# Reallocation of the PSUM banks (one accumulator for the attention values, four rotating work banks) with a regenerated job schedule

A Trainium2 kernel in raw Bass, reviewed for correctness before it was run.

## The reference

~~~python
import numpy as np
import jax
import jax.numpy as jnp
def _softmax(x, axis=-1):
    return jax.nn.softmax(x, axis=axis)
def _gelu(x):
    return jax.nn.gelu(x, approximate=True)
def _silu(x):
    return jax.nn.silu(x)
def _sigmoid(x):
    return jax.nn.sigmoid(x)
def _layernorm(x, axis=-1, eps=1e-05):
    m = jnp.mean(x, axis=axis, keepdims=True)
    v = jnp.var(x, axis=axis, keepdims=True)
    return (x - m) / jnp.sqrt(v + eps)
def _scatter_add(tgt, idx, src, axis=0):
    return tgt.at[idx].add(src)
def _segment_sum(src, seg, n):
    return jax.ops.segment_sum(src, seg, n)
kernel_name = 'mk_recurrent_d1_jaxref_r8_f07194'
def setup_inputs(seed: int=0):
    np.random.seed(seed)
    _w = jnp.asarray
    def _L0_attn_setup():
        import jax, jax.numpy as jnp
        import numpy as np
        key = jax.random.key(seed)
        ks = jax.random.split(key, 5)
        B, S, D = (1, 512, 256)
        H, Dh = (16, 128)
        scale = 1.0 / np.sqrt(D).astype(np.float32)
        return {'x': jax.random.normal(ks[0], (B, S, D), dtype=jnp.float32), 'W_K': jax.random.normal(ks[1], (H, Dh, D), dtype=jnp.float32) * scale, 'W_Q': jax.random.normal(ks[2], (H, Dh, D), dtype=jnp.float32) * scale, 'W_V': jax.random.normal(ks[3], (H, Dh, D), dtype=jnp.float32) * scale, 'W_O': jax.random.normal(ks[4], (D, H * Dh), dtype=jnp.float32) * scale}
    _L0_attn_in = _L0_attn_setup()
    def _L0_ffn_setup():
        import jax, jax.numpy as jnp
        import numpy as np
        B_, S, D = (4, 512, 256)
        OUT = 256
        E, R = (8, 16)
        ALPHA = 32.0
        SCALING = ALPHA / R
        key = jax.random.key(seed)
        ks = jax.random.split(key, 6)
        x = jax.random.normal(ks[0], (B_, S, D), dtype=jnp.float32)
        W_base = jax.random.normal(ks[1], (OUT, D), dtype=jnp.float32) * D ** (-0.5)
        b_base = jax.random.normal(ks[2], (OUT,), dtype=jnp.float32) * 0.01
        router_W = jax.random.normal(ks[3], (E, D), dtype=jnp.float32) * D ** (-0.5)
        A = jax.random.normal(ks[4], (E, R, D), dtype=jnp.float32) * D ** (-0.5)
        Bw = jax.random.normal(ks[5], (E, OUT, R), dtype=jnp.float32) * 0.02
        return {'x': x, 'W_base': W_base, 'b_base': b_base, 'router_W': router_W, 'A': A, 'Bw': Bw}
    _L0_ffn_in = _L0_ffn_setup()
    _d = {'L0_attn_x': _L0_attn_in['x'], 'L0_attn_W_K': _L0_attn_in['W_K'], 'L0_attn_W_Q': _L0_attn_in['W_Q'], 'L0_attn_W_V': _L0_attn_in['W_V'], 'L0_attn_W_O': _L0_attn_in['W_O'], 'L0_ffn_W_base': _L0_ffn_in['W_base'], 'L0_ffn_b_base': _L0_ffn_in['b_base'], 'L0_ffn_router_W': _L0_ffn_in['router_W'], 'L0_ffn_A': _L0_ffn_in['A'], 'L0_ffn_Bw': _L0_ffn_in['Bw']}
    _x0 = _d['L0_attn_x']
    _d['L0_attn_x'] = jax.random.normal(jax.random.fold_in(jax.random.key(seed), 1), (1, 2048, 256), dtype=_x0.dtype)
    del _x0
    return _d
def reference(L0_attn_x, L0_attn_W_K, L0_attn_W_Q, L0_attn_W_V, L0_attn_W_O, L0_ffn_W_base, L0_ffn_b_base, L0_ffn_router_W, L0_ffn_A, L0_ffn_Bw):
    def _L0_attn_ref(x, W_K, W_Q, W_V, W_O):
        import jax, jax.numpy as jnp
        import numpy as np
        b, pos, d_model = x.shape
        d_head = W_K.shape[1]
        k = jnp.einsum('ihd,bpd->biph', W_K, x)
        q = jnp.einsum('ihd,bpd->biph', W_Q, x)
        v = jnp.einsum('ihd,bpd->biph', W_V, x)
        scores = jnp.einsum('biph,biqh->biqp', k, q)
        mask = jnp.tril(jnp.ones((pos, pos), dtype=x.dtype))
        masked = scores * mask - jnp.float32(10000000000.0) * (1.0 - mask)
        attn = jax.nn.softmax(masked / jnp.sqrt(jnp.float32(d_head)), axis=-1)
        z = jnp.einsum('biqp,biph->biqh', attn, v)
        z_flat = jnp.transpose(z, (0, 2, 1, 3)).reshape(b, pos, -1)
        out = jnp.einsum('df,bqf->bqd', W_O, z_flat)
        return out
    def _L0_ffn_ref(x, W_base, b_base, router_W, A, Bw):
        import jax, jax.numpy as jnp
        import numpy as np
        B_, S, D = (4, 512, 256)
        OUT = 256
        E, R = (8, 16)
        ALPHA = 32.0
        SCALING = ALPHA / R
        base_out = jnp.einsum('bsd,od->bso', x, W_base) + b_base
        logits = jnp.einsum('bsd,ed->bse', jax.lax.stop_gradient(x), router_W)
        routing_probs = jax.nn.softmax(logits, axis=-1)
        expert_idx = jnp.argmax(routing_probs, axis=-1)
        onehot = jax.nn.one_hot(expert_idx, E, dtype=x.dtype)
        h = jnp.einsum('bsd,erd->bser', x, A)
        h = h * onehot[..., None]
        delta = jnp.einsum('bser,eor->bso', h, Bw)
        return base_out + delta * SCALING
    x = L0_attn_x
    xn = _layernorm(x, axis=-1)
    s = _L0_attn_ref(xn, L0_attn_W_K, L0_attn_W_Q, L0_attn_W_V, L0_attn_W_O)
    g = _silu(_L0_ffn_ref(xn, L0_ffn_W_base, L0_ffn_b_base, L0_ffn_router_W, L0_ffn_A, L0_ffn_Bw))
    x = x + s * g
    return x
_drawn_inputs = setup_inputs
def setup_inputs(seed=0):
    import zlib
    import numpy as np
    out = dict(_drawn_inputs(seed))
    spreads = {}
    factors = {'L0_ffn_b_base': 25.325}
    for name, (base, spread) in spreads.items():
        noise = np.random.default_rng([zlib.crc32(name.encode()), seed]).standard_normal(out[name].shape)
        drawn = base * np.exp(spread * noise) if base else spread * noise
        out[name] = jnp.asarray(drawn.astype(out[name].dtype))
    for name, factor in factors.items():
        out[name] = (out[name] * factor).astype(out[name].dtype)
    return out
~~~

## The kernel before

This version passed the check below.

~~~python
from collections import namedtuple
from contextlib import ExitStack
import concourse.bass as bass
from concourse import mybir
ALU = mybir.AluOpType
ACT = mybir.ActivationFunctionType
AX = mybir.AxisListType.X
F32 = mybir.dt.float32
F32R = mybir.dt.float32r
BF16 = mybir.dt.bfloat16
P = 128
TB = 4
BW = TB * P
LAG = 3
PROBS = LAG + 1
SCORE_BANKS = 3
SEED_AHEAD = 2
ORDER_LAG = 6
AUX_BANKS = 3
MASKED = -1.0e10
SCALING = 2.0
EPS = 1e-5
Score = namedtuple("Score", "n head g kt")
Value = namedtuple("Value", "n head g kt")
RowMax = namedtuple("RowMax", "aux head g q c last")
Project = namedtuple("Project", "aux ev which head b")
ProjectV = namedtuple("ProjectV", "aux ev pair b half")
SplitZ = namedtuple("SplitZ", "gi")
Sums = namedtuple("Sums", "aux gi")
Out = namedtuple("Out", "aux gi half")
Normed = namedtuple("Normed", "aux ev c b")
Base = namedtuple("Base", "b")
def number(kinds):
    plan, aux, ev = [], 0, 0
    for kind, args in kinds:
        if kind in (Normed, Project, ProjectV):
            plan.append(kind(aux, ev, *args))
            ev += 1
        elif kind in (RowMax, Sums, Out):
            plan.append(kind(aux, *args))
        else:
            plan.append(kind(*args))
            continue
        aux += 1
    return plan, aux, ev
def row_maxes(head, g, blocks=None):
    return [(RowMax, (head, g, q, c)) for c in (range(g + 1) if blocks is None else blocks) for q in range(TB)]
def mark_last(kinds):
    left = {}
    for kind, args in kinds:
        if kind is RowMax:
            left[args[:2]] = left.get(args[:2], 0) + 1
    whole = {args[:2] for kind, args in kinds if kind is RowMax and args[3] == args[1]}
    marked = []
    for kind, args in kinds:
        if kind is RowMax:
            left[args[:2]] -= 1
            args += (left[args[:2]] == 0 and args[:2] in whole,)
        marked.append((kind, args))
    return marked
def start_jobs(NB):
    kinds = [(Normed, (c, b)) for b in range(NB) for c in range(2)]
    kinds += [(Project, (w, 0, b)) for b in range(2) for w in "kq"] + [(Project, ("q", 0, 2))]
    return kinds + row_maxes(0, 0) + row_maxes(0, 1) + row_maxes(0, 2, (0, 1))
SCHEDULE = (
    "w V10 Pk02 V00 w M0202 Pk03 V01 w z7 | s7 | Pq03 | o70 M0222 v | v o71 M0311 | v M0212 S0 | M0232 v M0313 "
    "M0321 | v V11 M0333 V21 v Z0 | M0320 v M0332 | M0330 M0301 | O00 v v M0302 M0303 | v O01 M0322 | v M0300 | "
    "M0331 v M0310 Pk10 Pq11 | | v V20 v | M0323 M1120 | v M0312 v Pk11 | | S1 v Pq10 | M1131 v | M1010 Z1 M1020 "
    "v | v v O10 | V31 v | | v M1000 O11 v | v M1110 | M1121 S2 | Z2 v | V30 M1111 v Pq12 | M1130 v M1201 | v "
    "M1100 | M1030 v | v | M1101 v M1200 | O20 Pk12 v | M1220 v M1210 | M1232 M1212 M1222 v v M1230 v | O21 | "
    "M1202 Pq13 | v M1211 v S3 | M1322 | v M1310 Z3 M1221 | v | v O30 O31 | M1231 M1312 v | M1301 S4 v Z4 M1300 | "
    "v v Pk13 | M1321 Pk21 | M1311 v | v | M1332 v O40 | v M1302 | O41 M1330 v | v M1303 M1313 | M1331 v | M1333 "
    "v M1320 v M1323 | Pq21 v | | Pk20 v | v S5 | Z5 v M2121 | v | M2101 v Pq20 v | v | M2010 O50 O51 M2000 | v "
    "Pq22 | M2030 v | v M2020 | v v M2201 Z6 | M2120 v | S6 | M2221 v M2211 | M2131 v v M2230 | M2100 v O60 M2200 "
    "| M2210 v M2220 | O61 v | M2111 | M2110 v M2130 | v M2231 "
)
AFTER_LAST = "w w w z7 s7 o70 o71"
def plan_program(PAIRS, NB):
    steps = [(h, g, kt) for h in range(2 * PAIRS) for g in range(NB) for kt in range(TB * (g + 1))]
    listed = SCHEDULE.split("|")
    tiles, groups = len(steps) // PAIRS, 2 * NB
    assert NB == 4 and len(listed) == tiles
    kinds, values = start_jobs(NB), iter(range(len(steps)))
    def follow(codes, i):
        for code in codes.split():
            what, digits = code[0], tuple(int(digit) for digit in code[1:] if digit.isdigit())
            if what in "wzso" and i == 0:
                continue
            if what in "vw":
                m = next(values)
                kinds.append((Value, (m, *steps[m])))
            elif what in "ZSOzso":
                gi = (i if what.isupper() else i - 1) * groups + digits[0]
                kinds.append(({"Z": SplitZ, "S": Sums, "O": Out}[what.upper()], (gi, *digits[1:])))
            elif what == "V":
                kinds.append((ProjectV, (i, *digits)))
            elif 2 * i + digits[0] < 2 * PAIRS:
                head = 2 * i + digits[0]
                which = (code[1], head) if what == "P" else (head,)
                kinds.append(({"P": Project, "M": RowMax}[what], (*which, *digits[1:])))
    for n, step in enumerate(steps):
        kinds.append((Score, (n, *step)))
        follow(listed[n % tiles], n // tiles)
    follow(AFTER_LAST, PAIRS)
    assert next(values, None) is None
    kinds.insert(kinds.index((Sums, (groups * PAIRS - 1,))), (Base, (0,)))
    return number(mark_last(kinds))
def attention_layer(nc, x, wqk, wv, wo, ffn_w, lora_b, bias, out):
    S, D = x.shape[1], x.shape[2]
    DC = D // P
    NT, NB = S // P, S // BW
    H = wqk.shape[1]
    PAIRS = H // 2
    E = 8
    R = lora_b.shape[0] // E
    FW = D + E + E * R
    SCALE = float(P) ** -0.5
    assert DC == 2 and NT == TB * NB and H % 2 == 0 and E * R == P
    plan, AUX_JOBS, _ = plan_program(PAIRS, NB)
    TILES = 2 * TB * NB * (NB + 1) // 2
    GROUPS = 2 * NB
    with ExitStack() as ctx:
        def sb(name, shape, dt=F32):
            return ctx.enter_context(nc.sbuf_tensor(name, shape, dt))
        def sem(name):
            return ctx.enter_context(nc.semaphore(name))
        xT_hi, xT_lo = (sb(f"xT_{s}", [P, DC, S], F32R) for s in ("hi", "lo"))
        kT_hi, kT_lo = (sb(f"kT_{s}", [P, 6, BW], F32R) for s in ("hi", "lo"))
        qT_hi, qT_lo = (sb(f"qT_{s}", [P, NB, BW], F32R) for s in ("hi", "lo"))
        v_hi, v_lo = (sb(f"v_{s}", [P, NT, 2 * P], F32R) for s in ("hi", "lo"))
        probs = sb("probs", [P, PROBS, BW])
        p_hi, p_lo = (sb(f"p_{s}", [P, PROBS, BW], F32R) for s in ("hi", "lo"))
        z_hi, z_lo = (sb(f"z_{s}", [P, BW], F32R) for s in ("hi", "lo"))
        colsum = sb("colsum", [P, 2, BW])
        partmax = sb("partmax", [P, NB, TB, NB])
        rowmax = sb("rowmax", [P, NB, TB])
        spread = sb("spread", [P, 2, BW])
        maxrow = sb("maxrow", [P, NB, BW])
        sums = sb("sums", [P, 2, TB])
        rinv = sb("rinv", [P, 2, TB])
        acc = sb("acc", [P, NT, D])
        wraw = sb("wraw", [P, 3, BW])
        wqk_hi, wqk_lo = (sb(f"wqk_{s}", [P, 2, 2, DC, P], F32R) for s in ("hi", "lo"))
        wv_hi, wv_lo = (sb(f"wv_{s}", [P, DC, 2 * P], F32R) for s in ("hi", "lo"))
        wo_hi, wo_lo = (sb(f"wo_{s}", [P, 2, D], F32R) for s in ("hi", "lo"))
        ident = sb("ident", [P, P])
        ident_bf = sb("ident_bf", [P, P], BF16)
        mask_bf = sb("mask_bf", [P, P], BF16)
        mask_rows = sb("mask_rows", [P, BW])
        zeros = sb("zeros", [P, P])
        wait_slot = sb("wait_slot", [P, AUX_BANKS])
        ones = sb("ones", [P, P])
        ones_r = sb("ones_r", [P, P], F32R)
        stats = sb("stats", [P, NT, 6])
        moments = sb("moments", [P, NT, 2])
        rstd = sb("rstd", [P, 6, NT])
        rank = sb("rank", [P, TB, E])
        route = sb("route", [P, 6, TB, E])
        routed = sb("routed", [P, TB, E * R])
        rT_hi, rT_lo = (sb(f"rT_{s}", [P, TB, P], F32R) for s in ("hi", "lo"))
        gate = sb("gate", [P, 2, TB, D])
        masked_row = gate[:, :, :, :].rearrange("p a t d -> p (a t d)")[:, 0:AUX_BANKS * BW]\
            .rearrange("p (k n) -> p k n", k=AUX_BANKS)
        ps = ctx.enter_context(nc.psum_tensor("ps", [P, 8, BW], F32))
        st = [ps[:, k, :] for k in range(SCORE_BANKS)]
        zb = [ps[:, SCORE_BANKS + k, :] for k in range(2)]
        aux = [ps[:, SCORE_BANKS + 2 + k, :] for k in range(AUX_BANKS)]
        max_dram = nc.dram_tensor("max_dram", (H * NB, BW), F32, kind="Internal").ap()
        x_in = [sem(f"x_in{b}") for b in range(NB)]
        wqk_in, wv_in, wo_in = sem("wqk_in"), sem("wv_in"), sem("wo_in")
        weight_hi = sem("weight_hi")
        wqk_ready, wv_ready, wo_ready = sem("wqk_ready"), sem("wv_ready"), sem("wo_ready")
        consts = sem("consts")
        made = sem("made")
        moments_done = sem("moments_done")
        sqrt_done = sem("sqrt_done")
        normed = sem("normed")
        acc_clear = sem("acc_clear")
        aux_full = sem("aux_full")
        aux_hi = sem("aux_hi")
        aux_free = sem("aux_free")
        max_ready = sem("max_ready")
        max_out = sem("max_out")
        max_spread = [sem(f"max_spread{k}") for k in range(2)]
        max_ordered = sem("max_ordered")
        bits_set = sem("bits_set")
        seeded = sem("seeded")
        scores_ready = sem("scores_ready")
        probs_ready = sem("probs_ready")
        hi_ready = sem("hi_ready")
        lo_ready = sem("lo_ready")
        sum_done = sem("sum_done")
        rinv_ready = sem("rinv_ready")
        z_full = sem("z_full")
        z_hi_ready, z_lo_ready = sem("z_hi_ready"), sem("z_lo_ready")
        ffn_in = sem("ffn_in")
        ffn_w_ready = sem("ffn_w_ready")
        base_full = sem("base_full")
        routing = sem("routing")
        routed_ready = sem("routed_ready")
        routedT = sem("routedT")
        routedT_hi, routedT_lo = sem("routedT_hi"), sem("routedT_lo")
        lora_done = sem("lora_done")
        gated = sem("gated")
        x_again = [sem(f"x_again{k}") for k in range(2)]
        attended = sem("attended")
        result = sem("result")
        stored = sem("stored")
        def k_slot(head, b):
            return NB + b if head % 2 and b < 2 else b
        scores = [job for job in plan if isinstance(job, Score)]
        first_tile = {job.head * NB + job.g: job.n for job in scores if job.kt == 0}
        max_blocks = [job.head * NB + job.g for job in plan if isinstance(job, RowMax) and job.last]
        order_at, tile = [], 0
        for job in plan:
            if isinstance(job, Score):
                tile = job.n + 1
            elif isinstance(job, RowMax) and job.last:
                order_at.append(tile and min(tile - 1 + ORDER_LAG, first_tile[job.head * NB + job.g] - SEED_AHEAD))
        def columns(t):
            return P * (t.kt % TB) if t.kt // TB == t.g else 0
        def tiles_until(gi):
            return gi // GROUPS * TILES + sum(TB * (k % NB + 1) for k in range(gi % GROUPS + 1))
        def mm3(dst, w_hi, w_lo, m_hi, m_lo, first=True, last=True, seed=False):
            nc.tensor.matmul(dst, w_hi, m_hi, start=first, stop=False, skip_group_check=seed)
            nc.tensor.matmul(dst, w_hi, m_lo, start=False, stop=False, skip_group_check=seed)
            return nc.tensor.matmul(dst, w_lo, m_hi, start=False, stop=last, skip_group_check=seed)
        def ffn_banks(b):
            return ps[:, TB * (b % 2):TB * (b % 2 + 1), :]
        def routed_T(b):
            return ffn_banks(b + 1)[:, TB - 1, :].rearrange("p (t n) -> p t n", t=TB)
        def f32(ap):
            return ap.bitcast(F32)
        def evacuated(job):
            src = aux[job.aux % AUX_BANKS]
            if isinstance(job, Normed):
                cols = slice(job.b * BW, (job.b + 1) * BW)
                return src, xT_hi[:, job.c, cols], xT_lo[:, job.c, cols]
            if isinstance(job, ProjectV):
                t = TB * job.b + 2 * job.half
                return (src.rearrange("p (t n) -> p t n", t=2), v_hi[:, t:t + 2, :], v_lo[:, t:t + 2, :])
            hi, lo = (qT_hi, qT_lo) if job.which == "q" else (kT_hi, kT_lo)
            slot = job.b if job.which == "q" else k_slot(job.head, job.b)
            return src, hi[:, slot, :], lo[:, slot, :]
        block = ctx.enter_context(nc.Block())
        @block.sync
        def _(sp):
            xt = x[0].rearrange("(b t p) d -> b p t d", p=P, t=TB)
            for b in range(NB):
                sp.dma_start(acc[:, TB * b:TB * (b + 1), :], xt[b]).then_inc(x_in[b], 16)
                if b == 0:
                    sp.dma_start(wraw[:, 0, :], wqk[:, 0, :]).then_inc(wqk_in, 16)
                    sp.dma_start(wraw[:, 1, :], wv[:, 0, :]).then_inc(wv_in, 16)
                    sp.dma_start(wraw[:, 2, :], wo[:, 0, :]).then_inc(wo_in, 16)
            def weights(raw, src, nth, ready, count, arrived):
                sp.wait_ge(ready, count)
                sp.dma_start(wraw[:, raw, :], src[:, nth, :]).then_inc(arrived, 16)
            def ffn_weights():
                sp.wait_ge(wqk_ready, H)
                sp.wait_ge(wv_ready, PAIRS)
                sp.wait_ge(wo_ready, PAIRS)
                for c in range(DC):
                    sp.dma_start(wraw[:, c, 0:FW], ffn_w[:, c, :]).then_inc(ffn_in, 16)
                sp.dma_start(wraw[:, 2, 0:D], lora_b).then_inc(ffn_in, 16)
                sp.dma_start(wraw[:, 2, D:2 * D], bias.partition_broadcast(P)).then_inc(ffn_in, 16)
            blocks = 0
            for job in plan:
                if isinstance(job, RowMax) and job.last:
                    blocks += 1
                    row = max_dram[job.head * NB + job.g]
                    sp.wait_ge(max_ready, blocks)
                    sp.dma_start(row.rearrange("(p t) -> p t", t=TB), rowmax[:, job.g, :]).then_inc(max_out, 16)
                    sp.wait_ge(max_out, 16 * blocks)
                    k = (blocks - 1) % 2
                    if blocks > 2:
                        sp.wait_ge(max_ordered, blocks - 2)
                    sp.dma_start(spread[:, k, :], row.partition_broadcast(P)).then_inc(max_spread[k], 16)
                if not isinstance(job, Score):
                    continue
                i, at, last = job.n // TILES, job.n % TILES, job.n // TILES == PAIRS - 1
                if at == 0:
                    weights(0, wqk, 2 * i + 1, wqk_ready, 2 * i + 1, wqk_in)
                if at == 1 and not last:
                    weights(1, wv, i + 1, wv_ready, i + 1, wv_in)
                if at == 10 and not last:
                    weights(2, wo, i + 1, wo_ready, i + 1, wo_in)
                if at == 12 and not last:
                    weights(0, wqk, 2 * i + 2, wqk_ready, 2 * i + 2, wqk_in)
                if at == 12 and last:
                    ffn_weights()
            out_t = out[0].rearrange("(b t p) d -> b p t d", p=P, t=TB)
            sp.wait_ge(lo_ready, PAIRS * TILES)
            sp.wait_ge(sum_done, PAIRS * TILES)
            for b in range(NB):
                k = b % 2
                if b >= 2:
                    sp.wait_ge(result, b - 1)
                sp.dma_start(probs[:, 2 * k:2 * k + 2, :].rearrange("p a (t d) -> p (a t) d", d=D), xt[b])\
                  .then_inc(x_again[k], 16)
                if b:
                    sp.wait_ge(result, b)
                    sp.dma_start(out_t[b - 1], acc[:, TB * (b - 1):TB * b, :]).then_inc(stored, 16)
            sp.wait_ge(result, NB)
            sp.dma_start(out_t[NB - 1], acc[:, TB * (NB - 1):, :]).then_inc(stored, 16)
            sp.wait_ge(stored, 16 * NB)
        @block.gpsimd
        def _(pool):
            def split_weights(raw, hi, lo, arrived, count, nth, ready):
                pool.wait_ge(arrived, count)
                nc.gpsimd.tensor_tensor(hi, raw, zeros[:, 0:1].broadcast_to([P, raw.shape[-1]]), ALU.add)\
                  .then_inc(weight_hi, 1)
                pool.wait_ge(weight_hi, nth)
                nc.gpsimd.tensor_tensor(lo, raw, f32(hi), ALU.subtract).then_inc(ready, 1)
            def flat(t):
                return t.rearrange("p a b -> p (a b)") if len(t.shape) == 3 else t.rearrange("p a b c -> p (a b c)")
            nc.gpsimd.memset(ident[:, :], 0.0).then_inc(made, 1)
            nc.gpsimd.memset(ident_bf[:, :], 0.0).then_inc(made, 1)
            nc.gpsimd.memset(mask_bf[:, :], 0.0).then_inc(made, 1)
            nc.gpsimd.memset(mask_rows[:, :], 0.0).then_inc(made, 1)
            nc.gpsimd.memset(zeros[:, :], 0.0)
            nc.gpsimd.memset(ones[:, :], 1.0).then_inc(made, 1)
            for e in range(E):
                nc.gpsimd.memset(rank[:, :, e:e + 1], float(E - e))
            pool.wait_ge(made, 5)
            diagonal = dict(compare_op=ALU.not_equal, base=0, pattern=[[-1, P]], channel_multiplier=1)
            nc.gpsimd.affine_select(out=ident[:, :], in_=ident[:, :], fill=1.0, **diagonal)
            nc.gpsimd.affine_select(out=ident_bf[:, :], in_=ident_bf[:, :], fill=1.0, **diagonal)
            nc.gpsimd.affine_select(out=mask_bf[:, :], in_=mask_bf[:, :], compare_op=ALU.is_ge, fill=MASKED,
                                    base=0, pattern=[[1, P]], channel_multiplier=-1)
            nc.gpsimd.affine_select(out=mask_rows[:, BW - P:], in_=mask_rows[:, BW - P:], compare_op=ALU.is_ge,
                                    fill=MASKED, base=0, pattern=[[-1, P]], channel_multiplier=1)
            nc.gpsimd.tensor_copy(ones_r[:, :], ones[:, :]).then_inc(consts, 1)
            split_weights(wraw[:, 0, :], flat(wqk_hi[:, 0]), flat(wqk_lo[:, 0]), wqk_in, 16, 1, wqk_ready)
            split_weights(wraw[:, 1, :], flat(wv_hi[:, :, :]), flat(wv_lo[:, :, :]), wv_in, 16, 2, wv_ready)
            normed_jobs = sum(isinstance(job, Normed) for job in plan)
            pool.wait_ge(aux_full, normed_jobs)
            nc.gpsimd.memset(acc[:, :, :], 0.0).then_inc(acc_clear, 1)
            his = 2
            for job in plan:
                if not isinstance(job, Score):
                    continue
                n, c0 = job.n, columns(job)
                gi = job.head * NB + job.g
                total, tile = colsum[:, gi % 2, :], probs[:, n % PROBS, :]
                pool.wait_ge(probs_ready, n + 1)
                if job.kt == 0:
                    if job.g == 0:
                        nc.gpsimd.tensor_tensor(total[:, 0:P], tile[:, 0:P], zeros[:, :], ALU.add)
                elif job.kt == 1:
                    before = probs[:, (n - 1) % PROBS, :]
                    nc.gpsimd.tensor_tensor(total[:, c0:], before[:, c0:], tile[:, c0:], ALU.add)\
                      .then_inc(sum_done, 2)
                else:
                    pool.wait_ge(sum_done, n)
                    nc.gpsimd.tensor_tensor(total[:, c0:], total[:, c0:], tile[:, c0:], ALU.add)\
                      .then_inc(sum_done, 1)
                i, at, last = n // TILES, n % TILES, n // TILES == PAIRS - 1
                if at == 6:
                    split_weights(wraw[:, 2, :], flat(wo_hi[:, :, :]), flat(wo_lo[:, :, :]),
                                  wo_in, 16 * (i + 1), his + 1, wo_ready)
                    his += 1
                if at == 8:
                    split_weights(wraw[:, 0, :], flat(wqk_hi[:, 1]), flat(wqk_lo[:, 1]),
                                  wqk_in, 16 * (2 * i + 2), his + 1, wqk_ready)
                    his += 1
                if last:
                    for k, (step, raw, w_hi, w_lo) in enumerate((
                            (6, wraw[:, 0, 0:FW], flat(wqk_hi[:, 0])[:, 0:FW], flat(wqk_lo[:, 0])[:, 0:FW]),
                            (10, wraw[:, 2, 0:D], wv_hi[:, 0, :], wv_lo[:, 0, :]),
                            (14, wraw[:, 2, D:2 * D], wv_hi[:, 1, :], wv_lo[:, 1, :]),
                            (18, wraw[:, 1, 0:FW], flat(wqk_hi[:, 1])[:, 0:FW], flat(wqk_lo[:, 1])[:, 0:FW]))):
                        if at == TILES // 2 + step:
                            split_weights(raw, w_hi, w_lo, ffn_in, 64, his + 1, ffn_w_ready)
                            his += 1
                if at == TILES // 2 + 6 and not last:
                    split_weights(wraw[:, 0, :], flat(wqk_hi[:, 0]), flat(wqk_lo[:, 0]),
                                  wqk_in, 16 * (2 * i + 3), his + 1, wqk_ready)
                    his += 1
                if at == TILES // 2 + 14 and not last:
                    split_weights(wraw[:, 1, :], flat(wv_hi[:, :, :]), flat(wv_lo[:, :, :]),
                                  wv_in, 16 * (i + 2), his + 1, wv_ready)
                    his += 1
        @block.scalar
        def _(act):
            act.wait_ge(moments_done, 1)
            nc.scalar.activation(rstd[:, 1, :], rstd[:, 0, :], ACT.Sqrt).then_inc(sqrt_done, 1)
            def order_maxima(gi):
                block = max_blocks.index(gi)
                act.wait_ge(max_spread[block % 2], 16 * (block // 2 + 1))
                if gi >= NB:
                    act.wait_ge(seeded, tiles_until(gi - NB))
                nc.scalar.activation(maxrow[:, gi % NB, :].rearrange("p (t n) -> p t n", t=TB),
                                     spread[:, block % 2, :].rearrange("p (n t) -> p t n", t=TB),
                                     ACT.Copy, scale=-1.0).then_inc(max_ordered, 1)
            def seed(job):
                if job.n >= SCORE_BANKS:
                    act.wait_ge(hi_ready, job.n - SCORE_BANKS + 1)
                if job.kt == 0:
                    act.wait_ge(max_ordered, max_blocks.index(job.head * NB + job.g) + 1)
                c0 = columns(job)
                nc.scalar.activation(st[job.n % SCORE_BANKS][:, c0:], maxrow[:, job.g, c0:], ACT.Copy)\
                  .then_inc(seeded, 1)
            ordered = 0
            for job in plan:
                if isinstance(job, (Normed, Project, ProjectV)):
                    src, hi, _ = evacuated(job)
                    act.wait_ge(aux_full, job.aux + 1)
                    nc.scalar.activation(hi, src, ACT.Copy).then_inc(aux_hi, 1)
                elif isinstance(job, Score):
                    n, c0 = job.n, columns(job)
                    k = n % PROBS
                    while ordered < len(max_blocks) and order_at[ordered] <= n:
                        order_maxima(max_blocks[ordered])
                        ordered += 1
                    if n == 0:
                        act.wait_ge(bits_set, 1)
                        for ahead in scores[:SEED_AHEAD]:
                            seed(ahead)
                    act.wait_ge(scores_ready, n + 1)
                    if n >= PROBS:
                        act.wait_ge(sum_done, n - PROBS + 1)
                    src = st[n % SCORE_BANKS][:, c0:]
                    nc.scalar.activation(probs[:, k, c0:], src, ACT.Exp, scale=SCALE).then_inc(probs_ready, 1)
                    nc.scalar.activation(p_hi[:, k, c0:], src, ACT.Exp, scale=SCALE).then_inc(hi_ready, 1)
                    if n + SEED_AHEAD < len(scores):
                        seed(scores[n + SEED_AHEAD])
                elif isinstance(job, SplitZ):
                    act.wait_ge(z_full, job.gi + 1)
                    nc.scalar.activation(z_hi[:, :], zb[job.gi % 2], ACT.Copy).then_inc(z_hi_ready, 1)
            for b in range(NB):
                act.wait_ge(routedT, b + 1)
                nc.scalar.activation(rT_hi[:, :, :], routed_T(b), ACT.Copy).then_inc(routedT_hi, 1)
                act.wait_ge(lora_done, b + 1)
                if b >= 2:
                    act.wait_ge(attended, b - 1)
                nc.scalar.activation(gate[:, b % 2, :, :], ffn_banks(b)[:, :, 0:D], ACT.Silu).then_inc(gated, 1)
        @block.vector
        def _(dve):
            for b in range(NB):
                dve.wait_ge(x_in[b], 16)
                for t in range(TB * b, TB * (b + 1)):
                    op = nc.vector.bn_stats(stats[:, t, :], acc[:, t, :])
            op.then_inc(normed, 1)
            dve.wait_ge(normed, 1)
            for t in range(NT):
                op = nc.vector.bn_aggr(moments[:, t, :], stats[:, t, :])
            op.then_inc(normed, 1)
            dve.wait_ge(normed, 2)
            nc.vector.tensor_scalar(rstd[:, 0, :], moments[:, :, 1], EPS, None, ALU.add).then_inc(moments_done, 1)
            dve.wait_ge(sqrt_done, 1)
            r, v = rstd[:, 2, :], rstd[:, 0, :]
            nc.vector.reciprocal(r, rstd[:, 1, :]).then_inc(normed, 1)
            dve.wait_ge(normed, 3)
            nc.vector.tensor_tensor(rstd[:, 3, :], r, r, ALU.mult).then_inc(normed, 1)
            dve.wait_ge(normed, 4)
            nc.vector.scalar_tensor_tensor(rstd[:, 4, :], rstd[:, 3, :], -0.5, v, ALU.mult, ALU.mult)\
              .then_inc(normed, 1)
            dve.wait_ge(normed, 5)
            nc.vector.scalar_tensor_tensor(rstd[:, 5, :], rstd[:, 4, :], 1.5, r, ALU.add, ALU.mult)\
              .then_inc(normed, 1)
            dve.wait_ge(normed, 6)
            for t in range(NT):
                nc.vector.tensor_scalar(acc[:, t, :], acc[:, t, :], moments[:, t, 0:1], rstd[:, 5, t:t + 1],
                                        ALU.subtract, ALU.mult).then_inc(normed, 1)
            dve.wait_ge(consts, 1)
            def lo_part(n, c0):
                k = n % PROBS
                dve.wait_ge(hi_ready, n + 1)
                nc.vector.tensor_tensor(p_lo[:, k, c0:], probs[:, k, c0:], f32(p_hi[:, k, c0:]), ALU.subtract)\
                  .then_inc(lo_ready, 1)
            waiting = []
            for job in plan:
                if isinstance(job, (Normed, Project, ProjectV)):
                    src, hi, lo = evacuated(job)
                    dve.wait_ge(aux_hi, job.ev + 1)
                    nc.vector.tensor_tensor(lo, src, f32(hi), ALU.subtract).then_inc(aux_free, 1)
                elif isinstance(job, RowMax):
                    src = aux[job.aux % AUX_BANKS]
                    dst = partmax[:, job.g, job.q, job.c:job.c + 1]
                    dve.wait_ge(aux_full, job.aux + 1)
                    if job.c < job.g:
                        nc.vector.reduce_max(dst, src, axis=AX).then_inc(aux_free, 1)
                    else:
                        w = P * (job.q + 1)
                        k = job.aux % AUX_BANKS
                        nc.vector.memset(wait_slot[:, k:k + 1], 0.0)
                        nc.vector.tensor_tensor_reduce(
                            out=masked_row[:, k, 0:w], in0=src[:, 0:w], in1=mask_rows[:, BW - w:], scale=1.0,
                            scalar=-3.0e38, op0=ALU.add, op1=ALU.max, accum_out=dst).then_inc(aux_free, 1)
                    if job.last:
                        dve.wait_ge(aux_free, job.aux + 1)
                        nc.vector.reduce_max(rowmax[:, job.g, :], partmax[:, job.g, :, 0:job.g + 1],
                                             axis=AX).then_inc(max_ready, 1)
                elif isinstance(job, Score):
                    if waiting:
                        lo_part(*waiting.pop(0))
                    waiting.append((job.n, columns(job)))
                elif isinstance(job, Value):
                    while waiting and waiting[0][0] <= job.n:
                        lo_part(*waiting.pop(0))
                elif isinstance(job, SplitZ):
                    dve.wait_ge(z_hi_ready, job.gi + 1)
                    nc.vector.tensor_tensor(z_lo[:, :], zb[job.gi % 2], f32(z_hi[:, :]), ALU.subtract)\
                      .then_inc(z_lo_ready, 1)
                elif isinstance(job, Sums):
                    dve.wait_ge(aux_full, job.aux + 1)
                    nc.vector.reduce_sum(sums[:, job.gi % 2, :],
                                         aux[job.aux % AUX_BANKS].rearrange("p (t n) -> p t n", t=TB), axis=AX)\
                      .then_inc(aux_free, 1)
                    dve.wait_ge(aux_free, job.aux + 1)
                    nc.vector.reciprocal(rinv[:, job.gi % 2, :], sums[:, job.gi % 2, :]).then_inc(rinv_ready, 1)
                elif isinstance(job, Out):
                    dve.wait_ge(aux_full, job.aux + 1)
                    if job.half == 0:
                        dve.wait_ge(rinv_ready, job.gi + 1)
                    if job.gi == 0:
                        dve.wait_ge(acc_clear, 1)
                    for k in range(2):
                        q = 2 * job.half + k
                        dst = acc[:, TB * (job.gi % NB) + q, :]
                        op = nc.vector.scalar_tensor_tensor(
                            dst, aux[job.aux % AUX_BANKS][:, k * D:(k + 1) * D],
                            rinv[:, job.gi % 2, q:q + 1], dst, ALU.mult, ALU.add)
                    op.then_inc(aux_free, 1)
            def bcast(ap, k):
                return ap[:, :, None].broadcast_to([P, TB, k])
            def route_block(b):
                dve.wait_ge(base_full, b + 1)
                banks, step = ffn_banks(b), 5 * b
                logits = banks[:, :, D:D + E]
                def chain(op):
                    nonlocal step
                    step += 1
                    op.then_inc(routing, 1)
                    dve.wait_ge(routing, step)
                chain(nc.vector.reduce_max(route[:, 0, :, 0], logits, axis=AX))
                chain(nc.vector.tensor_tensor(route[:, 1], logits, bcast(route[:, 0, :, 0], E), ALU.is_equal))
                chain(nc.vector.tensor_tensor(route[:, 2], route[:, 1], rank[:, :, :], ALU.mult))
                chain(nc.vector.reduce_max(route[:, 3, :, 0], route[:, 2], axis=AX))
                chain(nc.vector.tensor_tensor(route[:, 4], route[:, 2], bcast(route[:, 3, :, 0], E), ALU.is_equal))
                for t in range(TB):
                    op = nc.vector.scalar_tensor_tensor(
                        routed[:, t, :].rearrange("p (e r) -> p e r", e=E),
                        banks[:, t, D + E:FW].rearrange("p (e r) -> p e r", e=E), SCALING,
                        route[:, 4, t, :][:, :, None].broadcast_to([P, E, R]), ALU.mult, ALU.mult)
                op.then_inc(routed_ready, 1)
            route_block(0)
            for b in range(NB):
                dve.wait_ge(routedT_hi, b + 1)
                nc.vector.tensor_tensor(rT_lo[:, :, :], routed_T(b), f32(rT_hi[:, :, :]), ALU.subtract)\
                  .then_inc(routedT_lo, 1)
                if b + 1 < NB:
                    route_block(b + 1)
                dve.wait_ge(gated, b + 1)
                k, a = b % 2, acc[:, TB * b:TB * (b + 1), :]
                dve.wait_ge(aux_free, AUX_JOBS)
                nc.vector.tensor_tensor(a, a, gate[:, k, :, :], ALU.mult).then_inc(attended, 1)
                dve.wait_ge(attended, b + 1)
                dve.wait_ge(x_again[k], 16 * (b // 2 + 1))
                nc.vector.tensor_tensor(a, a, probs[:, 2 * k:2 * k + 2, :].rearrange("p a (t d) -> p (a t) d", d=D),
                                        ALU.add).then_inc(result, 1)
        @block.tensor
        def _(pe):
            pe.wait_ge(consts, 1)
            for bank in st:
                for q in range(TB):
                    op = nc.tensor.matmul(bank[:, q * P:(q + 1) * P], ones_r[:, :], ones_r[:, :], start=q == 0,
                                          stop=True, skip_group_check=True)
            op.then_inc(bits_set, 1)
            def base(b, tiles):
                for t in tiles:
                    tok = TB * b + t
                    tile = slice(tok * P, (tok + 1) * P)
                    for c in range(DC):
                        w_hi, w_lo = (w[:, c].rearrange("p a b c -> p (a b c)")[:, 0:FW] for w in (wqk_hi, wqk_lo))
                        op = mm3(ffn_banks(b)[:, t, 0:FW], xT_hi[:, c, tile], xT_lo[:, c, tile], w_hi, w_lo,
                                 c == 0, c == DC - 1)
                    for w in (wv_hi, wv_lo):
                        op = nc.tensor.matmul(ffn_banks(b)[:, t, 0:D], ones_r[0:1, :], w[0:1, 1, :],
                                              start=False, stop=True, skip_group_check=True)
                if t == TB - 1:
                    op.then_inc(base_full, 1)
            made = {}
            for job in plan:
                if hasattr(job, "aux"):
                    dst = aux[job.aux % AUX_BANKS]
                    if job.aux >= AUX_BANKS:
                        pe.wait_ge(aux_free, job.aux - AUX_BANKS + 1)
                if isinstance(job, Normed):
                    for t in range(TB):
                        tok = TB * job.b + t
                        pe.wait_ge(normed, 6 + tok + 1)
                        op = nc.tensor.transpose(dst[:, t * P:(t + 1) * P],
                                                 acc[:, tok, job.c * P:(job.c + 1) * P], ident[:, :])
                    op.then_inc(aux_full, 1)
                    made["x", job.b] = job.aux
                elif isinstance(job, Project):
                    pe.wait_ge(wqk_ready, job.head + 1)
                    if job.head == 0:
                        pe.wait_ge(aux_free, made["x", job.b] + 1)
                    w, par = "qk".index(job.which), job.head % 2
                    cols = slice(job.b * BW, (job.b + 1) * BW)
                    for c in range(DC):
                        op = mm3(dst, wqk_hi[:, par, w, c, :], wqk_lo[:, par, w, c, :],
                                 xT_hi[:, c, cols], xT_lo[:, c, cols], c == 0, c == DC - 1)
                    op.then_inc(aux_full, 1)
                    made[job.which, job.head, job.b] = job.aux
                elif isinstance(job, ProjectV):
                    pe.wait_ge(wv_ready, job.pair + 1)
                    for t in range(2):
                        tok = TB * job.b + 2 * job.half + t
                        tile = slice(tok * P, (tok + 1) * P)
                        for c in range(DC):
                            op = mm3(dst[:, t * 2 * P:(t + 1) * 2 * P], xT_hi[:, c, tile], xT_lo[:, c, tile],
                                     wv_hi[:, c, :], wv_lo[:, c, :], c == 0, c == DC - 1)
                    op.then_inc(aux_full, 1)
                    made["v", job.pair, job.b] = job.aux
                elif isinstance(job, RowMax):
                    if (job.head, job.g, job.c) not in made:
                        made[job.head, job.g, job.c] = job.aux
                        pe.wait_ge(aux_free, max(made["q", job.head, job.g], made["k", job.head, job.c]) + 1)
                    w = P * (job.q + 1) if job.c == job.g else BW
                    nc.tensor.matmul(dst[:, 0:w], qT_hi[:, job.g, job.q * P:(job.q + 1) * P],
                                     kT_hi[:, k_slot(job.head, job.c), 0:w], start=True, stop=True)\
                      .then_inc(aux_full, 1)
                elif isinstance(job, Score):
                    n, c0 = job.n, columns(job)
                    pe.wait_ge(seeded, n + 1)
                    dst = st[n % SCORE_BANKS][:, c0:]
                    slot, tile = k_slot(job.head, job.kt // TB), slice(P * (job.kt % TB), P * (job.kt % TB + 1))
                    op = mm3(dst, kT_hi[:, slot, tile], kT_lo[:, slot, tile], qT_hi[:, job.g, c0:],
                             qT_lo[:, job.g, c0:], False, True, seed=True)
                    if job.kt // TB == job.g:
                        op = nc.tensor.matmul(dst[:, 0:P], ident_bf[:, :], mask_bf[:, :], start=False, stop=True,
                                              skip_group_check=True)
                    op.then_inc(scores_ready, 1)
                elif isinstance(job, Value):
                    n, c0 = job.n, columns(job)
                    gi, k = job.head * NB + job.g, n % PROBS
                    if job.head % 2 == 0 and job.kt == TB * job.g:
                        pe.wait_ge(aux_free, made["v", job.head // 2, job.kt // TB] + 1)
                    pe.wait_ge(lo_ready, n + 1)
                    dst = zb[gi % 2][:, c0:]
                    cols = slice(P * (job.head % 2), P * (job.head % 2 + 1))
                    op = mm3(dst, v_hi[:, job.kt, cols], v_lo[:, job.kt, cols], p_hi[:, k, c0:],
                             p_lo[:, k, c0:], job.kt == 0, job.kt == TB * (job.g + 1) - 1)
                    if job.kt == TB * (job.g + 1) - 1:
                        op.then_inc(z_full, 1)
                elif isinstance(job, Base):
                    pe.wait_ge(ffn_w_ready, DC + 2)
                    pe.wait_ge(hi_ready, PAIRS * TILES)
                    base(job.b, range(TB))
                elif isinstance(job, Sums):
                    pe.wait_ge(sum_done, tiles_until(job.gi))
                    for q in range(TB):
                        op = nc.tensor.transpose(dst[:, q * P:(q + 1) * P], colsum[:, job.gi % 2, q * P:(q + 1) * P],
                                                 ident[:, :])
                    op.then_inc(aux_full, 1)
                elif isinstance(job, Out):
                    pe.wait_ge(wo_ready, job.gi // GROUPS + 1)
                    pe.wait_ge(z_lo_ready, job.gi + 1)
                    for k in range(2):
                        tile = slice((2 * job.half + k) * P, (2 * job.half + k + 1) * P)
                        op = mm3(dst[:, k * D:(k + 1) * D], z_hi[:, tile], z_lo[:, tile],
                                 wo_hi[:, job.gi % GROUPS // NB, :], wo_lo[:, job.gi % GROUPS // NB, :])
                    op.then_inc(aux_full, 1)
            pe.wait_ge(aux_free, AUX_JOBS)
            for b in range(NB):
                if b:
                    pe.wait_ge(gated, b)
                if b + 1 < NB:
                    base(b + 1, (0, 1))
                pe.wait_ge(routed_ready, b + 1)
                for t in range(TB):
                    op = nc.tensor.transpose(routed_T(b)[:, t, :], routed[:, t, :], ident[:, :])
                op.then_inc(routedT, 1)
                if b + 1 < NB:
                    base(b + 1, (2,))
                pe.wait_ge(routedT_lo, b + 1)
                for t in range(TB):
                    dst = ffn_banks(b)[:, t, 0:D]
                    for k, (a, w) in enumerate(((rT_hi, wv_hi), (rT_hi, wv_lo), (rT_lo, wv_hi))):
                        op = nc.tensor.matmul(dst, a[:, t, :], w[:, 0, :], start=False, stop=k == 2,
                                              skip_group_check=True)
                op.then_inc(lora_done, 1)
                if b + 1 < NB:
                    base(b + 1, (3,))
def kernel(L0_attn_x, L0_attn_W_K, L0_attn_W_Q, L0_attn_W_V, L0_attn_W_O, L0_ffn_W_base, L0_ffn_b_base,
           L0_ffn_router_W, L0_ffn_A, L0_ffn_Bw):
    import numpy as np
    import concourse.bacc as bacc
    from concourse.bass_utils import run_bass_kernel_spmd
    f = np.ascontiguousarray
    x = f(np.asarray(L0_attn_x))
    H, Dh, D = L0_attn_W_Q.shape
    DC = D // 128
    def chunked(w):
        w = np.asarray(w)
        w = w.reshape(w.shape[:-1] + (DC, 128))
        return np.moveaxis(w, (-1, -2), (0, -2))
    wqk = f(np.stack([chunked(L0_attn_W_Q), chunked(L0_attn_W_K)], axis=2)).reshape(128, H, 2 * DC * Dh)
    wv = chunked(np.asarray(L0_attn_W_V).reshape(H // 2, 2 * Dh, D))
    wv = f(wv).reshape(128, H // 2, DC * 2 * Dh)
    wo = f(np.asarray(L0_attn_W_O).reshape(D, H, Dh).transpose(2, 1, 0)).reshape(Dh, H // 2, 2 * D)
    E, R, _ = L0_ffn_A.shape
    ffn_w = np.concatenate([np.asarray(L0_ffn_W_base), np.asarray(L0_ffn_router_W),
                            np.asarray(L0_ffn_A).reshape(E * R, D)], axis=0)
    ffn_w = f(chunked(ffn_w))
    lora_b = f(np.asarray(L0_ffn_Bw).transpose(0, 2, 1)).reshape(E * R, D)
    arrays = {"x": x, "wqk": wqk, "wv": wv, "wo": wo, "ffn_w": ffn_w, "lora_b": lora_b,
              "bias": f(np.asarray(L0_ffn_b_base))}
    nc = bacc.Bacc("TRN2", target_bir_lowering=False, num_devices=1)
    args = [nc.dram_tensor(f"{n}_dram", a.shape, mybir.dt.from_np(a.dtype), kind="ExternalInput").ap()
            for n, a in arrays.items()]
    out = nc.dram_tensor("out_dram", x.shape, mybir.dt.from_np(x.dtype), kind="ExternalOutput").ap()
    attention_layer(nc, *args, out)
    r = run_bass_kernel_spmd(nc, [{f"{n}_dram": a for n, a in arrays.items()}], core_ids=[0])
    return r.results[0]["out_dram"]
~~~

## The change

The change gives the rotating auxiliary jobs a fourth PSUM bank so that projections, row maxima, sums and output products can run further ahead of their evacuation. The bank comes from the attention-value accumulator, which shrinks from two alternating banks to one. A wait on `z_lo_ready` before each new value group and before the final base product protects the single accumulator. The job schedule is rebuilt for the new depth.

~~~diff
--- before.py
+++ after.py
@@ -15,9 +15,9 @@
 PROBS = LAG + 1
 SCORE_BANKS = 3
 SEED_AHEAD = 2
 ORDER_LAG = 6
-AUX_BANKS = 3
+AUX_BANKS = 4
 MASKED = -1.0e10
 SCALING = 2.0
 EPS = 1e-5
 Score = namedtuple("Score", "n head g kt")
@@ -62,18 +62,18 @@
     kinds = [(Normed, (c, b)) for b in range(NB) for c in range(2)]
     kinds += [(Project, (w, 0, b)) for b in range(2) for w in "kq"] + [(Project, ("q", 0, 2))]
     return kinds + row_maxes(0, 0) + row_maxes(0, 1) + row_maxes(0, 2, (0, 1))
 SCHEDULE = (
-    "w V10 Pk02 V00 w M0202 Pk03 V01 w z7 | s7 | Pq03 | o70 M0222 v | v o71 M0311 | v M0212 S0 | M0232 v M0313 "
-    "M0321 | v V11 M0333 V21 v Z0 | M0320 v M0332 | M0330 M0301 | O00 v v M0302 M0303 | v O01 M0322 | v M0300 | "
-    "M0331 v M0310 Pk10 Pq11 | | v V20 v | M0323 M1120 | v M0312 v Pk11 | | S1 v Pq10 | M1131 v | M1010 Z1 M1020 "
-    "v | v v O10 | V31 v | | v M1000 O11 v | v M1110 | M1121 S2 | Z2 v | V30 M1111 v Pq12 | M1130 v M1201 | v "
-    "M1100 | M1030 v | v | M1101 v M1200 | O20 Pk12 v | M1220 v M1210 | M1232 M1212 M1222 v v M1230 v | O21 | "
-    "M1202 Pq13 | v M1211 v S3 | M1322 | v M1310 Z3 M1221 | v | v O30 O31 | M1231 M1312 v | M1301 S4 v Z4 M1300 | "
-    "v v Pk13 | M1321 Pk21 | M1311 v | v | M1332 v O40 | v M1302 | O41 M1330 v | v M1303 M1313 | M1331 v | M1333 "
-    "v M1320 v M1323 | Pq21 v | | Pk20 v | v S5 | Z5 v M2121 | v | M2101 v Pq20 v | v | M2010 O50 O51 M2000 | v "
-    "Pq22 | M2030 v | v M2020 | v v M2201 Z6 | M2120 v | S6 | M2221 v M2211 | M2131 v v M2230 | M2100 v O60 M2200 "
-    "| M2210 v M2220 | O61 v | M2111 | M2110 v M2130 | v M2231 "
+    "Pk02 V11 V01 V00 w Pk03 w M0202 w z7 | M0222 s7 | Pq03 o70 | v | M0311 M0333 v | o71 v S0 v | M0212 M0232 Z0 "
+    "V21 M0313 M0301 M0321 | v V10 v | | M0332 M0312 M0330 v V20 | v | O00 O01 M0302 v v | v | v M0320 Pq11 M0310 "
+    "Z1 Pk11 | Pk10 | M0322 M0300 v M0323 v M0331 | v M0303 | V30 v | | v Pq10 | v | M1010 M1131 v v M1111 | v "
+    "M1020 V31 | S1 | O10 v | M1120 v O11 v Z2 | Pq12 v | M1130 | M1110 v M1121 | v M1000 | v S2 | v M1201 | "
+    "M1101 M1030 v | M1200 v | M1210 v | v M1100 M1231 Pk12 v | v M1232 M1202 | M1220 | v O20 | v Pq13 | S3 M1222 "
+    "v v | O21 | M1230 v Z3 M1212 M1310 M1221 | M1311 v | v M1211 | v O30 O31 | v M1302 Z4 | S4 M1312 Pk13 v | "
+    "M1322 M1301 v v M1300 | O40 | v O41 v | M1323 | M1333 Pk21 v | v M1303 M1321 v | Z5 Pq21 M1332 | M1320 M1330 "
+    "v | M1331 v M1313 v | M2101 | Pk20 v Pq20 v | v | v | M2010 S5 | v | v O50 | v v | O51 M2121 | M2120 v Z6 | "
+    "M2020 M2030 Pq22 v | v v | M2111 M2210 v M2201 | M2000 v S6 | v M2100 | v O60 | M2110 M2211 | v M2221 | v | "
+    "v M2230 O61 | v v M2220 | | M2130 M2231 v M2131 M2200 "
 )
 AFTER_LAST = "w w w z7 s7 o70 o71"
 def plan_program(PAIRS, NB):
     steps = [(h, g, kt) for h in range(2 * PAIRS) for g in range(NB) for kt in range(TB * (g + 1))]
@@ -162,10 +162,10 @@
         masked_row = gate[:, :, :, :].rearrange("p a t d -> p (a t d)")[:, 0:AUX_BANKS * BW]\
             .rearrange("p (k n) -> p k n", k=AUX_BANKS)
         ps = ctx.enter_context(nc.psum_tensor("ps", [P, 8, BW], F32))
         st = [ps[:, k, :] for k in range(SCORE_BANKS)]
-        zb = [ps[:, SCORE_BANKS + k, :] for k in range(2)]
-        aux = [ps[:, SCORE_BANKS + 2 + k, :] for k in range(AUX_BANKS)]
+        zb = ps[:, SCORE_BANKS, :]
+        aux = [ps[:, SCORE_BANKS + 1 + k, :] for k in range(AUX_BANKS)]
         max_dram = nc.dram_tensor("max_dram", (H * NB, BW), F32, kind="Internal").ap()
         x_in = [sem(f"x_in{b}") for b in range(NB)]
         wqk_in, wv_in, wo_in = sem("wqk_in"), sem("wv_in"), sem("wo_in")
         weight_hi = sem("weight_hi")
@@ -425,9 +425,9 @@
                     if n + SEED_AHEAD < len(scores):
                         seed(scores[n + SEED_AHEAD])
                 elif isinstance(job, SplitZ):
                     act.wait_ge(z_full, job.gi + 1)
-                    nc.scalar.activation(z_hi[:, :], zb[job.gi % 2], ACT.Copy).then_inc(z_hi_ready, 1)
+                    nc.scalar.activation(z_hi[:, :], zb, ACT.Copy).then_inc(z_hi_ready, 1)
             for b in range(NB):
                 act.wait_ge(routedT, b + 1)
                 nc.scalar.activation(rT_hi[:, :, :], routed_T(b), ACT.Copy).then_inc(routedT_hi, 1)
                 act.wait_ge(lora_done, b + 1)
@@ -499,9 +499,9 @@
                     while waiting and waiting[0][0] <= job.n:
                         lo_part(*waiting.pop(0))
                 elif isinstance(job, SplitZ):
                     dve.wait_ge(z_hi_ready, job.gi + 1)
-                    nc.vector.tensor_tensor(z_lo[:, :], zb[job.gi % 2], f32(z_hi[:, :]), ALU.subtract)\
+                    nc.vector.tensor_tensor(z_lo[:, :], zb, f32(z_hi[:, :]), ALU.subtract)\
                       .then_inc(z_lo_ready, 1)
                 elif isinstance(job, Sums):
                     dve.wait_ge(aux_full, job.aux + 1)
                     nc.vector.reduce_sum(sums[:, job.gi % 2, :],
@@ -639,17 +639,20 @@
                     gi, k = job.head * NB + job.g, n % PROBS
                     if job.head % 2 == 0 and job.kt == TB * job.g:
                         pe.wait_ge(aux_free, made["v", job.head // 2, job.kt // TB] + 1)
                     pe.wait_ge(lo_ready, n + 1)
-                    dst = zb[gi % 2][:, c0:]
+                    if job.kt == 0 and gi:
+                        pe.wait_ge(z_lo_ready, gi)
+                    dst = zb[:, c0:]
                     cols = slice(P * (job.head % 2), P * (job.head % 2 + 1))
                     op = mm3(dst, v_hi[:, job.kt, cols], v_lo[:, job.kt, cols], p_hi[:, k, c0:],
                              p_lo[:, k, c0:], job.kt == 0, job.kt == TB * (job.g + 1) - 1)
                     if job.kt == TB * (job.g + 1) - 1:
                         op.then_inc(z_full, 1)
                 elif isinstance(job, Base):
                     pe.wait_ge(ffn_w_ready, DC + 2)
                     pe.wait_ge(hi_ready, PAIRS * TILES)
+                    pe.wait_ge(z_lo_ready, PAIRS * GROUPS)
                     base(job.b, range(TB))
                 elif isinstance(job, Sums):
                     pe.wait_ge(sum_done, tiles_until(job.gi))
                     for q in range(TB):
~~~

## The check

The check is the build for the chip, then a run in the instruction-level simulator with its race detector on. The run must end, and the outputs must be finite and agree with the reference within bounds. The ways it can end:

A. it passes
B. a data race: two accesses to the same memory (SBUF, PSUM or DRAM) that nothing orders, a PSUM bank conflict among them
C. a semaphore race: a wait that different increments can meet, or an increment or clear that is not ordered with a wait and can change what the wait sees
D. deadlock or hang: instructions wait on each other for ever, whether the build finds the cycle, the simulator stops, or the run times out
E. NaN or inf turns up in an output or on the way
F. wrong values: finite, but they differ from the reference by more than the check allows
G. a read of memory that was never written or still holds another tile's data, or an access out of bounds
H. the build refuses the kernel: no space, an operand or instruction that the hardware rules do not allow, or a check of the builder such as low-precision accumulation
I. the chip stops the program with an error

## The review, before the run

**Banks and sizes.** Three score banks, `zb = ps[:, SCORE_BANKS, :]` (bank 3) and four aux banks (4–7) make eight. `masked_row` now needs 4·512 = 2048 columns, and `gate` has exactly 2·4·256 = 2048. SBUF sums to about 211,600 bytes per partition, under the 208 KiB that the Trainium skill's SBUF page gives as usable. Only `wait_slot` grows, by 4 bytes.

**Single `zb`, the riskiest place.** PE restarts the bank at `job.kt == 0` after `pe.wait_ge(z_lo_ready, gi)`. DVE's z_lo op waits for `z_hi_ready`, so both readers have finished. This is live only if SplitZ(gi-1) comes before that Value in the plan:
- Z0 is in entry 6 and value 4 in entry 7; Z1 13 and value 12 in 15; Z2 25 and value 24 in 26.
- Z3 42 and value 40 in 43; Z4 46 and value 44 in 47; Z5 54 and value 52 in 55; Z6 66 and value 64 in 67.
- z7 80 and value 0 of the next pair in 83.

All are in order. The `kt == 0` matmul has `start=True` and covers all 512 columns, so no partial sum survives.

**Single `z_hi`/`z_lo`.** SplitZ(gi+1) itself waits only for `z_full`, which covers both Out(gi) jobs if they precede the last Value of group gi+1 on PE. The tight cases are `v O11 v Z2` (O11 before value 23), O21 in 41 against value 39 in 42, O30/O31 in 45 against value 43 in 46, O51 in 65 against value 63 in 66, and `o71 v S0 v` (o71 before value 3). All hold.

**Schedule totals.** There are 80 entries. The 77 `v` plus 3 `w` give 640 values with `AFTER_LAST`. Every V, P, Z, S and O code occurs once. RowMax sets are complete: 4+16 for head 0, 4+8+12+16 for head 1, 4+8+8 for head 2.

**Probability ring.** With `PROBS = 4`, Value m must precede Score m+4. The worst lag is 3 (value 0 in entry 3, value 76 in entry 79, first `w` in entry 80).

**K, Q and V reuse.**
- `Pq13` is in entry 39, after Score 39. `Pk12` is in entry 35, after Score 35, the last reader of slot 2. `Pk03` follows Score 80.
- V11, V01 and V00 precede the `w` values but write token tiles 0–3 and 6–7, while those values read 13–15.
- Both V halves precede their diagonal Value: V10 in 7 before value 8 in 11, V20 in 9 before value 20 in 22, V31 in 22 before value 36 in 39.
- Each RowMax follows its Projects, so every `made` lookup succeeds.

**Row maxima.** Last jobs fall in entries 6, 16, 32, 35, 44, 56, 70 and 79. `order_at` gives 10, 22, 38, 41, 50, 62, 76 and 82, monotone and early enough to seed two tiles ahead. SP's `max_ordered, blocks - 2` always names an earlier ordering. `partmax` groups of successive heads do not overlap.

**`colsum`, `rinv`, weights.** S1 in 23 precedes Score 24; S3 in 40 precedes 44; S5 in 61 precedes 64. Each Out(gi) precedes Sums(gi+2). o71 in entry 5 precedes Score 6, after which Pool replaces `wo`. Weight splits at 46 and 54 come after their last readers.

**Aux rotation.** PE waits for `aux_free >= aux - 3`. DVE increments once per aux job in plan order, after ACT's read through `aux_hi`. The same rotation orders reuse of `masked_row` and `wait_slot`.

**Tail.** `base(0)` writes banks 0–3, and bank 3 now holds the last value group. Base sits between z7 and s7, and the new `pe.wait_ge(z_lo_ready, PAIRS * GROUPS)` waits for all 64 splits. `base(1)` takes banks 4–7 after `aux_free, AUX_JOBS`. That wait also orders the Silu writes to `gate` after the `masked_row` writes, through `lora_done`.

**Deadlock.** Every wait added or moved names a job earlier in the shared plan. ACT's seeds and DVE's one-tile lag also wait only on earlier work.

**Numerics.** The products and the order of accumulation into `acc` are unchanged. The seeded score banks 0–2 keep their written bits until Base. As the skill's PSUM page says, a starting matmul clears only its own bank, so traffic in banks 3–7 does not touch them.

The place deserving least trust is the `zb` and `z_hi` hand-over around entries 24–26 and 85–86.

A 92%, B 3%, C 0.5%, D 2%, E 0.5%, F 1%, G 0.5%, H 0.4%, I 0.1%.

Forecast: A

## The result

The version passed the check. It also gave the right result on a Trainium2 chip.

## An earlier try

An earlier version of this change failed with a data race:

~~~text
PsumBankConflict: PSUM bank conflict (core 0): PE WRITE(ps) and the earlier Activation READ(ps) both use PSUM bank 3, partitions 0-31, and nothing orders them: the earlier instruction is Activation instruction #2249 and engine PE is only synchronized with Activation instructions through #2248. Two engines may not access one 2048-byte PSUM bank within the same 32-partition quadrant at the same time, reads included and whether or not their bytes overlap (here partitions 0-127 on Activation and 0-127 on PE): the bank is one single-ported RAM per partition and the hardware does not arbitrate. On trn2 the NEFF runs to completion and NRT reports TRAINIUM_NC_ERROR_TYPE_PSUM_COLLISION (NRT_EXEC_COMPLETED_WITH_ERR, code 1004), a colliding read can return corrupted data and a colliding Activation or DVE write is mostly dropped; measured for every pairing of a PE write, an Activation read or write and a DVE read or write in one block, clean across quadrants and across banks. Order the two with a semaphore wait, or put them on different banks. (neuron-cc's scheduler fences such pairs, in a pass concourse does not run; Tile serializes the accesses to each PSUM bank.)
[cut]
~~~

From that version to this one:

~~~diff
--- before.py
+++ after.py
@@ -63,16 +63,16 @@
     kinds += [(Project, (w, 0, b)) for b in range(2) for w in "kq"] + [(Project, ("q", 0, 2))]
     return kinds + row_maxes(0, 0) + row_maxes(0, 1) + row_maxes(0, 2, (0, 1))
 SCHEDULE = (
-    "w V10 Pk02 V00 w M0202 Pk03 V01 w z7 | s7 | Pq03 | o70 M0222 v | v o71 M0311 | v M0212 S0 | M0232 v Z0 M0313 "
-    "M0321 | v V11 M0333 V21 v | M0320 v M0332 | M0330 M0301 | O00 v v M0302 M0303 | v O01 M0322 | v M0300 | "
-    "M0331 v Z1 M0310 Pk10 Pq11 | | v V20 v | M0323 M1120 | v M0312 v Pk11 | | S1 v Pq10 | M1131 v | M1010 M1020 "
-    "v | v v O10 | V31 v | | v M1000 O11 v Z2 | v M1110 | M1121 S2 | v | V30 M1111 v Pq12 | M1130 v M1201 | v "
-    "M1100 | M1030 v | v | M1101 v M1200 | O20 Pk12 v | M1220 v M1210 | M1232 M1212 M1222 v v M1230 v | O21 | "
-    "M1202 Pq13 | v M1211 v S3 | M1322 | v Z3 M1310 M1221 | v | v O30 O31 | M1231 M1312 v | M1301 S4 v Z4 M1300 | "
-    "v v Pk13 | M1321 Pk21 | M1311 v | v | M1332 v O40 | v M1302 | O41 M1330 v | v Z5 M1303 M1313 | M1331 v | "
-    "M1333 v M1320 v M1323 | Pq21 v | | Pk20 v | v S5 | v M2121 | v | M2101 v Pq20 v | v | M2010 O50 O51 M2000 | "
-    "v Z6 Pq22 | M2030 v | v M2020 | v v M2201 | M2120 v | S6 | M2221 v M2211 | M2131 v v M2230 | M2100 v O60 "
-    "M2200 | M2210 v M2220 | O61 v | M2111 | M2110 v M2130 | v M2231 "
+    "Pk02 V11 V01 V00 w Pk03 w M0202 w z7 | M0222 s7 | Pq03 o70 | v | M0311 M0333 v | o71 v S0 v | M0212 M0232 Z0 "
+    "V21 M0313 M0301 M0321 | v V10 v | | M0332 M0312 M0330 v V20 | v | O00 O01 M0302 v v | v | v M0320 Pq11 M0310 "
+    "Z1 Pk11 | Pk10 | M0322 M0300 v M0323 v M0331 | v M0303 | V30 v | | v Pq10 | v | M1010 M1131 v v M1111 | v "
+    "M1020 V31 | S1 | O10 v | M1120 v O11 v Z2 | Pq12 v | M1130 | M1110 v M1121 | v M1000 | v S2 | v M1201 | "
+    "M1101 M1030 v | M1200 v | M1210 v | v M1100 M1231 Pk12 v | v M1232 M1202 | M1220 | v O20 | v Pq13 | S3 M1222 "
+    "v v | O21 | M1230 v Z3 M1212 M1310 M1221 | M1311 v | v M1211 | v O30 O31 | v M1302 Z4 | S4 M1312 Pk13 v | "
+    "M1322 M1301 v v M1300 | O40 | v O41 v | M1323 | M1333 Pk21 v | v M1303 M1321 v | Z5 Pq21 M1332 | M1320 M1330 "
+    "v | M1331 v M1313 v | M2101 | Pk20 v Pq20 v | v | v | M2010 S5 | v | v O50 | v v | O51 M2121 | M2120 v Z6 | "
+    "M2020 M2030 Pq22 v | v v | M2111 M2210 v M2201 | M2000 v S6 | v M2100 | v O60 | M2110 M2211 | v M2221 | v | "
+    "v M2230 O61 | v v M2220 | | M2130 M2231 v M2131 M2200 "
 )
 AFTER_LAST = "w w w z7 s7 o70 o71"
 def plan_program(PAIRS, NB):
@@ -651,6 +651,7 @@
                 elif isinstance(job, Base):
                     pe.wait_ge(ffn_w_ready, DC + 2)
                     pe.wait_ge(hi_ready, PAIRS * TILES)
+                    pe.wait_ge(z_lo_ready, PAIRS * GROUPS)
                     base(job.b, range(TB))
                 elif isinstance(job, Sums):
                     pe.wait_ge(sum_done, tiles_until(job.gi))
~~~

## Which parts matter

Each of these was run through the same check:

- the change without its part at lines 19 to 19 (from `AUX_BANKS = 3`) of the kernel before: passed the check
- the change without its part at lines 429 to 429 (from `nc.scalar.activation(z_hi[:, :], zb[job.gi % 2], ACT.Copy).then_inc(z_`) of the kernel before: was refused by the build ("AssertionError: activation partition size mismatch: AP[0] has 128 partitions, AP[1] has 512 partitions /   line 719, in kernel: attention_layer(nc, *args, out) /   line 383, in attention_layer: @block.scalar")
- the change without its part at lines 643 to 652 (from `dst = zb[gi % 2][:, c0:]`) of the kernel before: was refused by the build ("IndexError: too many indices for AP: access pattern is 1-dimensional, but 2 were indexed /   line 716, in kernel: attention_layer(nc, *args, out) /   line 562, in attention_layer: @block.tensor")

## Why

**One bank for the value sums.** `zb = ps[:, SCORE_BANKS, :]` is bank 3. PE writes it, ACT copies it into `z_hi`, then DVE subtracts it into `z_lo`. The next group restarts the bank only after `if job.kt == 0 and gi:` / `pe.wait_ge(z_lo_ready, gi)`.

DVE's split waits for `z_hi_ready` and then raises `z_lo_ready`, so this one count covers both readers. It rises once per SplitZ, from one engine, and no other increment can meet the wait.

**Base, which the earlier try decides.** `ffn_banks(0)` is banks 0 to 3, so Base also writes bank 3. The earlier try lacked `pe.wait_ge(z_lo_ready, PAIRS * GROUPS)`, and its check reported PE writing bank 3 against Activation instruction #2249.

The activation calls ahead of the tail are 1 square root, 64 orderings, 640 seeds, 1280 exponentials, 200 evacuations and 64 splits, which is 2249. Numbered from one, #2249 is therefore the last SplitZ and #2248 is the last `p_hi` exponential. `pe.wait_ge(hi_ready, PAIRS * TILES)` reaches exactly that exponential, which matches "only synchronized with Activation instructions through #2248". The added wait covers the missing instruction.

The kernel before did not need this line. Its last group, 63, is odd and used `zb[1]`, bank 4. Bank 3 held group 62, and Out(62), earlier on PE, had already waited for that split. Giving up the second bank made Base depend on the last split.

**Why the job order had to change.** The new wait at `kt == 0` holds PE in mid-plan. In the old order, `v V11 M0333 V21 v Z0` starts with value 4, the first of group 1. On PE, value 4 would wait for `z_lo_ready` 1, and V11 comes after it. On ACT, the evacuation of V11 comes before SplitZ(0) and waits for PE's V11. PE would wait for ACT and ACT for PE. That combination was not run.

The new order has Z0 in entry 6 and value 4 in entry 7, and the later groups keep the same relation.

**Single `z_hi` and `z_lo`.** On ACT, SplitZ(gi+1) itself waits only for `z_full`. That wait covers Out(gi) when Out(gi) precedes the last value of group gi+1 on PE. In `o71 v S0 v`, o71 comes before value 3. If it came after that value, `z_full` would no longer cover it, and unless another wait of ACT on PE came between, the split could overwrite `z_hi` while Out still read it (not run).

**Four work banks.** `pe.wait_ge(aux_free, job.aux - AUX_BANKS + 1)` follows the constant, and `masked_row` takes 4·512 columns of a `gate` with 2048. The run with `AUX_BANKS = 3` passed, so the new order does not rely on the fourth bank.

**What the evidence leaves open.** The earlier try differs in both the job order and the Base wait, and no run separates them; the instruction count ties the report to the Base wait. The two runs with `zb` parts left out were refused for their shapes, so they say nothing about the `kt == 0` wait. No run shown isolates that wait.

## On a chip

This version was also right in a run on a Trainium2 chip, so little is left open here. By the Trainium skill's page "PSUM — Partial Sum Buffer", the hardware does not arbitrate bank collisions and raises an error or returns wrong data when accesses overlap. One clean chip run alone would therefore not prove the order; it rests on the waits in the code, which the race detector checked.

## The review in hindsight

The forecast was right. Two steps decided it. One was the table of SplitZ positions against the first value of each next group. The other was the tail paragraph, which saw that "bank 3 now holds the last value group" and that the new `z_lo_ready` wait counts all 64 splits.

The second is the very place where the earlier try failed, yet the review named the hand-over around entries 24–26 and 85–86 as least trusted. `ffn_banks(0)` spanning banks 0 to 3 deserved at least the same rank.

"This is live only if SplitZ(gi-1) comes before that Value" is also stronger than the code requires. ACT skips Value jobs and DVE only does its low parts there. A SplitZ directly after the Value would still run. It deadlocks when a job between the two makes ACT or DVE wait for later PE work.

## What to carry to other kernels

When a double-buffered PSUM bank becomes single, list every later writer of that bank, including tail code that reaches it through another view such as a range of banks. For each writer, check that its waits cover every earlier reader, on each engine that reads the bank; in the earlier try the wait stopped one Activation instruction short. Then check that a wait newly placed in the middle of a shared job order does not hold up work that its own signaller needs first.
